# A change to a kernel

A Trainium2 kernel in raw Bass. Each change is traced through the code before it is run; then its result is given, and at the end why.

## The inputs

The reference program's inputs, by name, type and shape:

~~~text
L0_attn_a_x: float32 [16, 512, 128]
L0_attn_a_Wqk: float32 [128, 256]
L0_attn_a_bqk: float32 [256]
L0_attn_a_Wv: float32 [128, 128]
L0_attn_a_bv: float32 [128]
L0_attn_a_Wn: float32 [128, 16]
L0_attn_a_bn: float32 [16]
L0_attn_a_Wo: float32 [128, 128]
L0_attn_a_bo: float32 [128]
L0_attn_b_wq: float32 [128, 128]
L0_attn_b_bq: float32 [128]
L0_attn_b_wk: float32 [128, 128]
L0_attn_b_bk: float32 [128]
L0_attn_b_wv: float32 [128, 128]
L0_attn_b_bv: float32 [128]
L0_attn_b_wo: float32 [128, 128]
L0_attn_b_bo: float32 [128]
L0_ffn_router_w: float32 [128, 16]
L0_ffn_gate_w: float32 [16, 128, 128]
L0_ffn_up_w: float32 [16, 128, 128]
L0_ffn_down_w: float32 [16, 128, 128]
~~~

## The kernel

This version passes the check below. Parts that the changes do not touch are left out, as marked.

~~~python
from contextlib import ExitStack
import concourse.bass as bass
from concourse import mybir
F32 = mybir.dt.float32
BF16 = mybir.dt.bfloat16
I32 = mybir.dt.int32
U32 = mybir.dt.uint32
ALU = mybir.AluOpType
ACT = mybir.ActivationFunctionType
AX = mybir.AxisListType
P = 128
D = 128
# ... lines 13 to 20 left out
TB = SEQ // P
# ... lines 22 to 44 left out
CALLS = B + 3
LNMAX = -(-K * CAP // UR)
def build(nc, w, out):
    ctx = ExitStack()
    with ctx:
# ... lines 50 to 86 left out
        before = sb("before", [P, P], BF16)
# ... lines 88 to 213 left out
        bank = [pb(f"bank{i}") for i in range(4)] + [pair[i // 2][:, i % 2, :] for i in range(4)]
        names = ("w_in w_in2 stacks_zero vm_zero consts0 consts1 consts2 consts3 ms0 ms1 wnr x_in0 x_in1 bias_added " + " ".join(f"{k}_{n}" for k in ("att", "ffn") for n in "xn_ready tp_done xT_ready".split()) + " stats moments rs rstd_ready "
# ... lines 216 to 220 left out
                 "slg_ready got0 got1 comb0 combined "
# ... lines 222 to 235 left out
        def each_batch(eng, body):
# ... lines 237 to 241 left out
            body(B - 2, B // 2 - 1, 0, fetch=False)
            body(B - 1, B // 2 - 1, 1, next=False, fetch=False)
        @block.sync
        def _(sp):
# ... lines 246 to 258 left out
            for h in range(2):
                sp.dma_start(xs[:, tiles_of(h), :], x_b[h]).then_inc(s[f"x_in{h}"], 16)
            def stacks(n, i, h):
# ... lines 262 to 265 left out
                for m, (cq, ck) in enumerate(PRODUCTS):
                    rows = slice(m * DH, (m + 1) * DH)
                    for stack, parts, c in ((stackq, qparts, cq), (stackk, kparts, ck)):
                        sp.dma_start(stack[h][rows, :, :], parts[h][c].rearrange("(d h) t -> d h t", h=H)).then_inc(
                            s[f"stack_in{h}"], 16)
            def x_ahead(i, h):
                sp.wait_ge(s[f"x_in{h}"], (i + 1) * 16)
                sp.dma_start(xs[:, tiles_of(2 * i + 2 + h), :], x_b[2 * i + 2 + h]).then_inc(s[f"x_in{h}"], 16)
# ... lines 274 to 338 left out
            with sp.Fori(0, B) as i:
                sp.wait_ge(s["combined"], i + 1 + B)
# ... lines 341 to 343 left out
        def _(pool):
# ... lines 345 to 397 left out
            def fetch(g, h):
# ... lines 399 to 432 left out
            def attention_a(b, u, h, last=True, next=True, fetch=True):
                if last:
                    add_bias(b - 1, b - 1, a_bo)
                if next:
# ... lines 437 to 441 left out
                if next:
# ... lines 443 to 452 left out
            fetch(0, 0)
# ... lines 454 to 456 left out
            fetch(1, 1)
            fetched(0, 1)
            def body(b, u, h, last=True, next=True, fetch_=True):
                if last:
                    add_bias(b - 1, b - 1 + B, b_bo)
                if fetch_:
                    fetch(b + 2, h)
                if next:
# ... lines 465 to 470 left out
            each_batch(pool, lambda b, u, h, last=True, next=True, fetch=True: body(b, u, h, last, next, fetch))
# ... lines 472 to 474 left out
            fetch(B, 0)
            with pool.Fori(0, B // 2 - 1) as i:
                for h in range(2):
                    fetch(2 * i + h + 1 + B, 1 - h)
                    fetched(i + B // 2, h)
            fetch(2 * B - 1, 1)
# ... lines 481 to 483 left out
        def _(act):
# ... lines 485 to 493 left out
            def apply_norm(b, n, dst, kind, q, call):
                act.wait_ge(s["rstd_ready"], call + 1)
# ... lines 496 to 523 left out
            def attention_a(b, u, h, last=True, next=True, fetch=True):
                if next:
# ... lines 526 to 528 left out
                if fetch:
# ... lines 530 to 574 left out
            def first_parts(n, k):
                act.wait_ge(s["bproj_done"], n + 1)
                act.activation(qT[:, :], bank[2][:, :], ACT.Identity, bias=cols[:, 3:4])
                act.activation(part[0][:, 0, :], bank[2][:, :], ACT.Identity, bias=cols[:, 3:4])
                act.activation(kTs[k][:, :], bank[3][:, :], ACT.Identity, bias=cols[:, 4:5])
                act.activation(part[1][:, 0, :], bank[3][:, :], ACT.Identity, bias=cols[:, 4:5]).then_inc(s["first_parts"], 1)
            def selected_exp(b):
                act.wait_ge(s["aneg_done"], b + 1)
                act.activation(aexp[:, :], bank[1][:, :], ACT.Exp, bias=aneg[:, 0:1], scale=SCALE,
                               accum_out=asum[:, 0:1]).then_inc(s["aexp_done"], 1)
            def largest(b):
                act.wait_ge(s["mT_done"], b + 1)
                act.activation(mT[:, :], bank[0][0:H, :], ACT.Copy, scale=SCALE).then_inc(s["mTs_done"], 1)
            def turned_exp(b):
                act.wait_ge(s["aeT_done"], b + 1)
                act.activation(aexpT[:, :], bank[0][:, :], ACT.Copy).then_inc(s["aeT_ready"], 1)
            def finish(b):
                turned(b + B, "ffn", xfT)
                route_exp(b + B)
            def body(b, u, h, last=True, next=True, fetch=True):
                if last:
                    largest(b - 1)
                if next:
                    turned(b + 1 + B, "att", xnT, bank[2])
                    first_parts(b + 1, 1 - h)
                if last:
                    selected_exp(b - 1)
                if next:
                    second_parts(b + 1 + B)
                if last:
                    turned_exp(b - 1)
                    apply_norm(b - 1, b - 1 + B, xnf[1 - h], "ffn", 0, b + 2 + CALLS)
                if fetch:
                    apply_norm(b + 2, b + 2 + B, xna, "att", int(last), b + 2 + CALLS)
                if last:
                    finish(b - 1)
            apply_norm(0, B, xna, "att", 0, CALLS)
            turned(B, "att", xnT, bank[2])
            first_parts(0, 0)
            second_parts(B)
            apply_norm(1, B + 1, xna, "att", 0, CALLS + 1)
            each_batch(act, body)
            largest(B - 1)
            selected_exp(B - 1)
            turned_exp(B - 1)
            apply_norm(B - 1, 2 * B - 1, xnf[1], "ffn", 0, B + 2 + CALLS)
            finish(B - 1)
            experts(1)
        @block.vector
        def _(dve):
            dve.sem_inc(s["y_ready"], 1)
            for t in (*stackq, *stackk):
                last = dve.memset(t[STACK:P, :, :], 0.0)
            last.then_inc(s["stacks_zero"], 1)
            dve.wait_ge(s["consts2"], 1)
# ... lines 630 to 642 stand in the diff
                    last = dve.bn_aggr(mv[:, j, :], st[:, j, :])
                last.then_inc(s["moments"], 1)
                dve.wait_ge(s["moments"], call + 1)
                dve.tensor_scalar(lnv[:, 0:W], mv[:, 0:W, 1], EPS, None, ALU.add).then_inc(s["rs"], 1)
                dve.tensor_scalar(lnh[:, 0:W], mv[:, 0:W, 1], EPS, -0.5, ALU.add, ALU.mult)
# ... lines 648 to 654 stand in the diff
                    dve.wait_ge(s["rs"], call * 11 + 3 + 3 * r)
                    dve.tensor_tensor(lnu[:, 0:W], lnt[:, 0:W], lnh[:, 0:W], ALU.mult).then_inc(s["rs"], 1)
# ... lines 657 to 665 stand in the diff
                dve.tensor_reduce(lmax[:, :], lg, AX.X, ALU.max).then_inc(s["lmax_done"], 1)
                dve.wait_ge(s["lmax_done"], g + 1)
                dve.tensor_tensor(lsub[:, :, :], lg, lmax[:, :].unsqueeze(2).to_broadcast([P, TB, E]),
                                  ALU.subtract).then_inc(s["lsub_done"], 1)
            def route_top(g):
                dve.wait_ge(s["lexp_done"], g + 1)
                settle(dve)
                for j in range(TB):
                    last = dve.max(top8[:, j, :], lexp[:, j, :])
                last.then_inc(s["top_done"], 1)
                dve.tensor_reduce(lsum[:, :], lexp[:, :, :], AX.X, ALU.add).then_inc(s["lsum_done"], 1)
                dve.wait_ge(s["top_done"], g + 1)
                settle(dve)
                for j in range(TB):
                    last = dve.max_index(top8i[:, j, :], top8[:, j, :], lexp[:, j, :])
                last.then_inc(s["topi_done"], 1)
                dve.wait_ge(s["lsum_done"], g + 1)
                dve.reciprocal(linv[:, :], lsum[:, :]).then_inc(s["linv_done"], 1)
                dve.wait_ge(s["topi_done"], g + 1)
                dve.tensor_copy(topf[:, :, :], top8i[:, :, 0:K]).then_inc(s["topf_done"], 1)
                dve.wait_ge(s["linv_done"], g + 1)
                dve.tensor_tensor(topw[:, :, :], top8[:, :, 0:K], linv[:, :].unsqueeze(2).to_broadcast([P, TB, K]), ALU.mult)
                dve.wait_ge(s["topf_done"], g + 1)
                for k in range(K):
                    last = dve.tensor_tensor(oneh[:, :, k, :], eiota[:, :].unsqueeze(1).to_broadcast([P, TB, E]),
                                             topf[:, :, k:k + 1].to_broadcast([P, TB, E]), ALU.is_equal)
                last.then_inc(s["oneh_done"], 1)
                dve.wait_ge(s["oneh_done"], g + 1)
                dve.tensor_reduce(ohnew[:, :], oneh[:, :, :, :].rearrange("p t k e -> p (k e) t"), AX.X,
                                  ALU.add).then_inc(s["ohnew_done"], 1)
                dve.tensor_scalar(sbase[:, :, :], topf[:, :, :], float(SPAN), None, ALU.mult).then_inc(s["sbase_done"], 1)
            def route_rows(b, g, h, at):
                dve.wait_ge(s["rank_done"], g + 1)
                dve.tensor_tensor(rkoh[:, :, :], at[:, P:2 * P].rearrange("p (t e) -> p t e", e=E),
                                  oneh[:, :, :, :].rearrange("p t k e -> p (t k) e"), ALU.mult).then_inc(s["rkoh_done"], 1)
                dve.wait_ge(s["ohnew_done"], g + 1)
                dve.tensor_tensor(ohsum[:, :], ohsum[:, :], ohnew[:, :], ALU.add).then_inc(s["ohsum_done"], 1)
                dve.wait_ge(s["rkoh_done"], g + 1)
                dve.tensor_reduce(rank[:, :, :].rearrange("p t k -> p (t k)"), rkoh[:, :, :], AX.X, ALU.add).then_inc(s["rk_done"], 1)
                dve.wait_ge(s["rk_done"], g + 1)
                dve.tensor_scalar(keep[:, :, :], rank[:, :, :], float(CAP), None, ALU.is_lt)
                dve.tensor_tensor(soff[:, :, :], rank[:, :, :], ksign[:, :, :], ALU.mult).then_inc(s["soff_done"], 1)
                dve.wait_ge(s["sbase_done"], g + 1)
                dve.wait_ge(s["soff_done"], g + 1)
                dve.scalar_tensor_tensor(out=sval[:, :, :], in0=sbase[:, :, :], scalar=float(-UNSENT), in1=soff[:, :, :],
                                         op0=ALU.add, op1=ALU.add).then_inc(s["sval_done"], 1)
                dve.tensor_tensor(wts[:, bass.ds(b * TB * K, TB * K)].rearrange("p (t k) -> p t k", k=K),
                                  topw[:, :, :], keep[:, :, :], ALU.mult)
                dve.wait_ge(s["sval_done"], g + 1)
                dve.tensor_tensor(sgo[:, :, :], sval[:, :, :], kbase[:, :, :], ALU.add).then_inc(s["sgo_done"], 1)
                dve.wait_ge(s["sgo_done"], g + 1)
                dve.tensor_tensor(soff[:, :, :], sgo[:, :, :], keep[:, :, :], ALU.mult).then_inc(s["keep_done"], 1)
                dve.wait_ge(s["keep_done"], g + 1)
                dve.tensor_scalar(sli[h][:, :].rearrange("p (t k) -> p t k", k=K), soff[:, :, :], float(UNSENT), None,
                                  ALU.add).then_inc(s["slots_ready"], 1)
                dve.tensor_copy(expt[:, bass.ds(b * TB * K, TB * K)].rearrange("p (t k) -> p t k", k=K), topf[:, :, :])
                dve.tensor_scalar(sent[:, bass.ds(b * TB * K, TB * K)].rearrange("p (t k) -> p t k", k=K),
                                  soff[:, :, :], float(UNSENT), None, ALU.add).then_inc(s["w_ready"], 1)
            dve.wait_ge(s["w_in"], 16 * 13)
            def scaled_q(b, h):
                dve.wait_ge(s["einv_ready"], b + 1)
                dve.wait_ge(s["q_done"], b + 1)
                dve.scalar_tensor_tensor(out=qTs[h][:, :], in0=bank[0][:, :], scalar=cols[:, 0:1], in1=einv[:, :],
                                         op0=ALU.add, op1=ALU.mult).then_inc(s["qT_ready"], 1)
            def k_and_v(b, h, half):
                dve.wait_ge(s["kv_done"], 2 * b + half + 1)
                dve.tensor_tensor(toks[h][:, 2 * half:2 * half + 2, :], bank[3][:, :].rearrange("p (t n) -> p t n", t=2),
                                  a_kvb[:, :].unsqueeze(1).to_broadcast([P, 2, 2 * D]), ALU.add).then_inc(s["tok_ready"], 1)
            def masked_scores(b, n, first):
                if not (first and n < 4):
                    dve.wait_ge(s["pv_done"], b * UA + n - 3)
                dve.wait_ge(s["sc_done"], b * UA + n + 1)
                dve.tensor_tensor(pT[n % 4][:, :, :], bank[4 + n % 4].rearrange("p (j t) -> p j t", j=GH),
                                  causal[:, :].unsqueeze(1).to_broadcast([P, GH, P]), ALU.mult).then_inc(s["pT_ready"], 1)
            def masked_state(b, c):
                dve.wait_ge(s["state_done"], b * (TB - 1) + c + 1)
                dve.tensor_tensor(stm[c % 2][:, :].rearrange("p (h d) -> p h d", h=H),
                                  bank[2][:, 0:D].rearrange("p (h d) -> p h d", h=H),
                                  headof[:, :].unsqueeze(2).to_broadcast([P, H, DH]), ALU.mult).then_inc(s["stm_ready"], 1)
            def residual_a(b):
                dve.wait_ge(s["bias_added"], b + 1)
                dve.wait_ge(s["o_done"], b + 1)
                xb = xs[:, tiles_of(b), :]
                dve.tensor_tensor(xb, xb, bank[0][:, :].rearrange("p (t d) -> p t d", t=TB), ALU.add).then_inc(s["x1_ready"], 1)
                dve.wait_ge(s["x1_ready"], b + 1)
            def attention_a(b, u, h, last=True, next=True, fetch=True):
                for n in range(UA):
                    masked_scores(b, n, not last)
                    if n % NG == 2 and n // NG < TB - 1:
                        masked_state(b, n // NG)
                    if next and n == 2:
# ... lines 757 to 773 stand in the diff
            dve.wait_ge(s["x_in0"], 16)
            norm(0, 0)
            scaled_q(0, 0)
            for half in range(2):
                k_and_v(0, 0, half)
            dve.wait_ge(s["x_in1"], 16)
            norm(1, 1)
            each_batch(dve, attention_a)
            b = B - 1
            residual_a(b)
            norm(B + 2, b)
            route_max(b, bank[0])
            route_top(b)
            route_rows(b, b, 1, bank[0])
            def tables(layer):
                n = [layer * 17]
                def link(ins):
                    n[0] += 1
                    ins.then_inc(s["tb"], 1)
                    dve.wait_ge(s["tb"], n[0])
                def wide(t):
                    return t[:, :]
                tc = unitcol[:, 0:1].to_broadcast([P, E])
                dve.wait_ge(s["counts_done"], layer + 1)
                link(dve.tensor_scalar(cnt[:, :, :], bank[1][:, 0:K * E].rearrange("p (k e) -> p k e", k=K),
                                       float(CAP), None, ALU.min))
                dve.tensor_tensor(tailf[:, :], ebase[:, :], cnt[:, 1, :], ALU.add)
                link(dve.tensor_tensor(ntok[:, :], cnt[:, 0, :], cnt[:, 1, :], ALU.add))
                link(dve.tensor_tensor(over[:, :, :], ntok[:, :].unsqueeze(2).to_broadcast([P, E, LNMAX]),
                                       mstep[:, :].unsqueeze(1).to_broadcast([P, E, LNMAX]), ALU.is_gt))
                link(dve.tensor_reduce(ntile[:, :], over[:, :, :], AX.X, ALU.add))
                link(dve.tensor_tensor_scan(tend[:, :], ones[:, 0:E], ntile[:, :], 0.0, ALU.mult, ALU.add))
                link(dve.tensor_tensor(tstart[:, :], tend[:, :], ntile[:, :], ALU.subtract))
                dve.tensor_tensor(past[:, :], tc, wide(tend), ALU.is_ge)
                dve.tensor_tensor(reached[:, :], tc, wide(tstart), ALU.is_ge)
                link(dve.scalar_tensor_tensor(out=rowof[:, :], in0=tstart[:, :], scalar=float(-UR), in1=ebase[:, :],
                                              op0=ALU.mult, op1=ALU.add))
                dve.tensor_tensor(here[:, :], reached[:, :], past[:, :], ALU.subtract)
                dve.tensor_reduce(texp[:, :], past[:, :], AX.X, ALU.add)
                link(dve.tensor_tensor(rowof[:, :], rowof[:, :], cnt[:, 0, :], ALU.subtract))
                dve.tensor_reduce(hsum[:, :], here[:, :], AX.X, ALU.add)
                dve.tensor_scalar(texpc[:, :], texp[:, :], float(E - 1), None, ALU.min)
                dve.tensor_scalar(tlin[:, :], unitcol[:, :], float(UR), float(-DUMMY), ALU.mult, ALU.add)
                link(dve.tensor_tensor(toff[:, :], here[:, :], wide(rowof), ALU.mult))
                dve.tensor_reduce(toffs[:, :], toff[:, :], AX.X, ALU.add)
                link(dve.tensor_tensor(tlin2[:, :], tlin[:, :], hsum[:, :], ALU.mult))
                link(dve.scalar_tensor_tensor(out=trow[:, :], in0=tlin2[:, :], scalar=float(DUMMY), in1=toffs[:, :],
                                              op0=ALU.add, op1=ALU.add))
                dve.tensor_copy(tails[0:1, :], tailf[0:1, :]).then_inc(s["tables"], 1)
                dve.wait_ge(s["table_done"], layer + 1)
                dve.tensor_copy(table[0:1, :], bank[1][0:1, 0:2 * UNITS]).then_inc(s["tables"], 1)
                dve.memset(ohsum[:, :], 0.0)
                dve.wait_ge(s["w_ready"], B * (layer + 1))
                link(dve.tensor_tensor(whose[:, :, :], expt[:, :].unsqueeze(2).to_broadcast([P, NT * K, E]),
                                       eiota[:, :].unsqueeze(1).to_broadcast([P, NT * K, E]), ALU.is_equal))
                link(dve.tensor_tensor(whose[:, :, :], whose[:, :, :], rowof[:, :].unsqueeze(1).to_broadcast([P, NT * K, E]),
                                       ALU.mult))
                dve.tensor_scalar(kept[:, :], sent[:, :], float(DUMMY), None, ALU.is_lt)
# ... lines 832 to 870 left out
            def add_second(b, h, g):
                dve.wait_ge(s["comb0"], g + 1)
                add_choice(b, h, 1, s["combined"])
# ... lines 874 to 899 left out
                dve.tensor_tensor(idg[:, :, :], headrow[:, :, :], m8f[:, :].unsqueeze(1).to_broadcast([H, H, SLOTU]),
                                  ALU.mult).then_inc(s["idg_done"], 1)
            def selections(b):
                dve.wait_ge(s["idx_done"], b + 1)
                dve.tensor_copy(idc[:, :], bank[1][:, P:P + 1]).then_inc(s["idc_done"], 1)
                dve.tensor_tensor(selT[:, :, :], bank[1][:, 0:P].unsqueeze(1).to_broadcast([P, TB, P]),
                                  tokcol[:, :].unsqueeze(2).to_broadcast([P, TB, P]), ALU.is_equal)
                dve.wait_ge(s["idc_done"], b + 1)
                dve.tensor_scalar(sel[:, :], tokrow[:, :], idc[:, 0:1], None, ALU.is_equal).then_inc(s["sel_done"], 1)
            def selected_q(b):
                dve.wait_ge(s["qsel_done"], b + 1)
                dve.tensor_tensor(qsel[:, :].rearrange("p (h u) -> p h u", h=H), bank[0][:, 0:P].rearrange("p (h u) -> p h u", h=H),
                                  headof[:, :].unsqueeze(2).to_broadcast([P, H, SLOTU]), ALU.mult).then_inc(s["qsel_ready"], 1)
            def selected_max(b):
                dve.wait_ge(s["att_done"], b + 1)
                dve.tensor_reduce(amax[:, :], bank[1][:, :], AX.X, ALU.max).then_inc(s["amax_done"], 1)
                dve.wait_ge(s["amax_done"], b + 1)
                dve.tensor_scalar(aneg[:, :], amax[:, :], -SCALE, None, ALU.mult).then_inc(s["aneg_done"], 1)
            def context(b):
                dve.wait_ge(s["aexp_done"], b + 1)
                dve.reciprocal(ainv[:, :], asum[:, :]).then_inc(s["ainv_done"], 1)
                dve.wait_ge(s["cx_done"], b + 1)
                dve.tensor_tensor(cxm[:, :], bank[1][:, 0:P], block8[:, :], ALU.mult).then_inc(s["cx_ready"], 1)
            def context_out(b):
                dve.wait_ge(s["cw_done"], b + 1)
                dve.wait_ge(s["ainv_done"], b + 1)
                dve.tensor_scalar(cwo[:, :], bank[0][:, 0:D], ainv[:, 0:1], None, ALU.mult).then_inc(s["cw_ready"], 1)
            def residual(b):
                dve.wait_ge(s["bias_added"], b + B + 1)
                dve.wait_ge(s["bo_done"], b + 1)
                xb = xs[:, tiles_of(b), :]
                dve.tensor_tensor(xb, xb, bank[1][:, :].rearrange("p (t d) -> p t d", t=TB), ALU.add).then_inc(s["x1_ready"], 1)
                dve.wait_ge(s["x1_ready"], b + B + 1)
            def body(b, u, h, last=True, next=True, fetch=True):
                for n in range(PAIRS):
                    largest(b, h, n)
                    if fetch and n == 0:
                        indices(b + 2, h)
                    if last and n == 2:
                        top_queries(b - 1)
                    if last and n == 4:
                        selections(b - 1)
                    if last and n == 7:
                        selected_q(b - 1)
                    if last and n == 10:
                        selected_max(b - 1)
                    if last and n == 15:
                        context(b - 1)
                    if fetch and n == 16:
                        add_first(b + 2, h, b + 2)
                    if fetch and n == 17:
                        add_second(b + 2, h, b + 2)
                    if last and n == 17:
                        context_out(b - 1)
                    if next and n == 18:
# ... lines 955 to 969 stand in the diff
            add_second(0, 0, 0)
            dve.wait_ge(s["combined"], 1)
            norm(CALLS, 0)
            add_first(1, 1, 1)
            add_second(1, 1, 1)
            q_and_v(0, 0)
            dve.wait_ge(s["combined"], 2)
            norm(CALLS + 1, 1)
            each_batch(dve, body)
            b = B - 1
            top_queries(b)
            selections(b)
            selected_q(b)
            selected_max(b)
            context(b)
            context_out(b)
            residual(b)
            norm(B + 2 + CALLS, b)
            route_max(b + B, bank[1])
            route_top(b + B)
            route_rows(b, b + B, 1, bank[1])
            tables(1)
            experts(1)
            dve.wait_ge(s["w_ready"], 2 * B)
            indices(0, 0)
            with dve.Fori(0, B // 2 - 1) as i:
                for h in range(2):
                    indices(2 * i + h + 1, 1 - h)
                    add_first(2 * i + h, h, 2 * i + h + B)
                    add_second(2 * i + h, h, 2 * i + h + B)
            indices(B - 1, 1)
            for h in range(2):
                add_first(B - 2 + h, h, 2 * B - 2 + h)
                add_second(B - 2 + h, h, 2 * B - 2 + h)
        @block.tensor
        def _(pe):
            def turn(n, kind, src, dst=bank[0]):
                pe.wait_ge(s[kind + "_xn_ready"], n + 1)
                for j in range(TB):
                    last = pe.transpose(dst[:, j * P:(j + 1) * P], src[:, j, :], ident[:, :])
                last.then_inc(s[kind + "_tp_done"], 1)
            def logits(g, lg):
                pe.wait_ge(s["ffn_xT_ready"], g + 1)
                for j in range(TB):
                    last = pe.matmul(lg[:, j * E:(j + 1) * E], xfT[:, j * P:(j + 1) * P], rt_w[:, :], start=True, stop=True)
                last.then_inc(s["logits_done"], 1)
            def ranks(g, lg):
                pe.wait_ge(s["oneh_done"], g + 1)
                KE = K * E
                rk = lg[:, P:2 * P]
                pe.matmul(rk.rearrange("p (t n) -> p t n", n=KE), onesb[:, :],
                          ohsum[:, :].unsqueeze(1).to_broadcast([P, TB, KE]), start=True, stop=False)
                for j in range(TB - 1):
                    pe.matmul(lg[:, P + (j + 1) * KE:2 * P].rearrange("p (t n) -> p t n", n=KE), onesb[:, :],
                              oneh[:, j, :, :].rearrange("p k e -> p (k e)").unsqueeze(1).to_broadcast([P, TB - 1 - j, KE]),
# ... lines 1025 to 1044 left out
                    t = 2 * half + j
                    last = pe.matmul(bank[3][:, j * 2 * D:(j + 1) * 2 * D], xnT[:, t * P:(t + 1) * P], a_wkv[:, :],
                                     start=True, stop=True)
                last.then_inc(s["kv_done"], 1)
            def scores_a(b, h, n, first):
                c, g = n // NG, n % NG
                if not (first and n < 4):
                    pe.wait_ge(s["pT_ready"], b * UA + n - 3)
                for j in range(GH):
                    last = pe.matmul(bank[4 + n % 4][:, j * P:(j + 1) * P], stackk[h][:, GH * g + j, c * P:(c + 1) * P],
                                     stackq[h][:, GH * g + j, c * P:(c + 1) * P], start=True, stop=True)
                last.then_inc(s["sc_done"], 1)
            def state(b, h, c):
                if c:
                    pe.wait_ge(s["stm_ready"], b * (TB - 1) + c)
                else:
                    pe.wait_ge(s["tok_ready"], 2 * b + 2)
                pe.matmul(bank[2][:, 0:D], toks[h][:, c, 0:D], toks[h][:, c, D:2 * D], start=(c == 0), stop=True,
                          skip_group_check=True).then_inc(s["state_done"], 1)
            def values(b, h, n):
                c, g = n // NG, n % NG
                if g == 0 and c:
                    pe.wait_ge(s["stm_ready"], b * (TB - 1) + c)
                    pe.matmul(bank[1][:, c * P:(c + 1) * P], stm[(c - 1) % 2][:, :], qTs[h][:, c * P:(c + 1) * P],
                              start=True, stop=False, skip_group_check=True)
                pe.wait_ge(s["pT_ready"], b * UA + n + 1)
                pe.wait_ge(s["vm_ready"], b * TB + c + 1)
                for j in range(GH):
                    last = pe.matmul(bank[1][32 * g:32 * g + 32, c * P:(c + 1) * P],
                                     vm[:, c, j * P + 32 * g:j * P + 32 * g + 32], pT[n % 4][:, j, :],
                                     start=(c == 0 and j == 0), stop=(j == GH - 1), skip_group_check=True)
                last.then_inc(s["pv_done"], 1)
            def out_a(b):
                pe.wait_ge(s["ctxT_ready"], b + 1)
                for j in range(TB):
                    last = pe.matmul(bank[0][:, j * D:(j + 1) * D], ctxT[:, j * P:(j + 1) * P], a_wo[:, :], start=True, stop=True)
                last.then_inc(s["o_done"], 1)
            def attention_a(b, u, h, last=True, next=True, fetch=True):
                pe.wait_ge(s[f"stack_in{h}"], (u + 1) * 32 * len(PRODUCTS))
                for n in range(UA):
                    scores_a(b, h, n, not last)
                    if next and n == 0:
                        turn(b + 1, "att", xna, bank[3])
                    if next and n == 1:
                        project_nq(b + 1)
                    if next and n == 2:
                        project_k(b + 1)
                    if n == 2 and last:
                        pe.wait_ge(s["ctxT_ready"], b)
                    if n >= 2:
                        values(b, h, n - 2)
                    if n % NG == 1 and n // NG < TB - 1:
                        state(b, h, n // NG)
                    if last and n == 3:
                        if next:
                            pe.wait_ge(s["qT_ready"], b + 2)
# ... lines 1101 to 1113 stand in the diff
            turn(0, "att", xna, bank[3])
            project_nq(0)
            project_k(0)
            for half in range(2):
                project_kv(0, half)
            each_batch(pe, attention_a)
            b = B - 1
            out_a(b)
            turn(b, "ffn", xnf[1])
            logits(b, bank[0])
            ranks(b, bank[0])
            def tables(layer):
                pe.wait_ge(s["ohsum_done"], B * (layer + 1))
                pe.matmul(bank[1][:, 0:K * E], onesb[:, :], ohsum[:, :], start=True, stop=True).then_inc(s["counts_done"], 1)
                pe.wait_ge(s["tb"], 17 * layer + 11)
                for n, src in enumerate((trow, texpc)):
                    last = pe.matmul(bank[1][0:1, n * UNITS:(n + 1) * UNITS], src[:, 0:1], ident[:, 0:UNITS], start=True, stop=True)
                last.then_inc(s["table_done"], 1)
            def experts(layer):
                base = layer * GROUPS
                pe.wait_ge(s["tables"], 2 * (layer + 1))
                pe.wait_ge(s["w_in2"], 16 * 13)
                def turn_x(g, r, i):
                    pe.wait_ge(s[f"xe_in{r}"], (i + 1 + layer * (GROUPS // NX)) * 16 * GU)
                    for j in range(GT):
                        last = pe.transpose(bank[0][:, j * P:(j + 1) * P], xe[r][:, j, :], ident[:, :])
                    last.then_inc(s["xe_tp"], 1)
                def experts_of(g):
                    return [pe.value_load(table[0:1, bass.ds(g * GU + u + UNITS, 1)], min_val=0, max_val=E - 1) for u in range(GU)]
                def gate_up(g, h, ex):
                    pe.wait_ge(s["xeT_ready"], g + 1 + base)
                    for j in range(GT):
                        last = pe.matmul(bank[3 + 2 * h + j // 2][:, j % 2 * 2 * D:(j % 2 + 1) * 2 * D], xeT[h][:, j, :],
                                         gu_w[:, bass.ds(ex[j // UT], 1), :].rearrange("p a n -> p (a n)"), start=True, stop=True)
                    last.then_inc(s["gu_done"], 1)
                def turn_h(g, h):
                    pe.wait_ge(s["hid_done"], g + 1 + base)
                    pe.wait_ge(s["hidT_ready"], g + base + 1)
                    for j in range(GT):
                        last = pe.transpose(bank[1][:, j * P:(j + 1) * P], hid[h][:, j, :], ident[:, :])
                    last.then_inc(s["hid_tp"], 1)
                def down(g, h, ex):
                    pe.wait_ge(s["hidT_ready"], g + 2 + base)
                    pe.wait_ge(s["y_ready"], g + base + 1)
                    for j in range(GT):
                        last = pe.matmul(bank[7][:, j * D:(j + 1) * D], hidT[h][:, j, :],
                                         dn_w[:, bass.ds(ex[j // UT], 1), :].rearrange("p a n -> p (a n)"), start=True, stop=True)
                    last.then_inc(s["y_done"], 1)
                def stage(g, r, i, known, edge=None):
                    h = r % 2
                    ex = experts_of(g)
                    if edge is None or edge >= 2:
                        done = known[r - 2] if r >= 2 else experts_of(g - 2)
                    known.append(ex)
                    gate_up(g, h, ex)
                    if edge is None or edge < GROUPS - 1:
# ... lines 1170 to 1213 left out
            def spread_indices(b):
                pe.wait_ge(s["idg_done"], b + 1)
                idr = idg[:, :, :].rearrange("h a u -> h (a u)")
                pe.matmul(bank[1][:, 0:P], ones[0:H, :], idr, start=True, stop=True)
                pe.matmul(bank[1][:, P:P + 1], idr, ones[0:H, 0:1], start=True, stop=True).then_inc(s["idx_done"], 1)
            def select_q(b, h):
                pe.wait_ge(s["sel_done"], b + 1)
                pe.wait_ge(s["btok_ready"], b + 1)
                for t in range(TB):
                    last = pe.matmul(bank[0][:, 0:P], toks[h][:, t, 0:D], selT[:, t, :], start=(t == 0), stop=(t == TB - 1))
                last.then_inc(s["qsel_done"], 1)
            def selected_scores(b, h):
                pe.wait_ge(s["qsel_ready"], b + 1)
                pe.matmul(bank[1][:, :], qsel[:, :], kTs[h][:, :], start=True, stop=True).then_inc(s["att_done"], 1)
            def turn_exp(b):
                pe.wait_ge(s["aexp_done"], b + 1)
                for t in range(TB):
                    last = pe.transpose(bank[0][:, t * P:(t + 1) * P], aexp[:, t * P:(t + 1) * P], ident[:, :])
                last.then_inc(s["aeT_done"], 1)
            def context(b, h):
                pe.wait_ge(s["aeT_ready"], b + 1)
                for t in range(TB):
                    last = pe.matmul(bank[1][:, 0:P], toks[h][:, t, D:2 * D], aexpT[:, t * P:(t + 1) * P], start=(t == 0), stop=(t == TB - 1))
                last.then_inc(s["cx_done"], 1)
            def context_out(b):
                pe.wait_ge(s["cx_ready"], b + 1)
                pe.matmul(bank[0][:, 0:D], cxm[:, :], b_wo[:, :], start=True, stop=True).then_inc(s["cw_done"], 1)
            def scatter_context(b):
                pe.wait_ge(s["cw_ready"], b + 1)
                for t in range(TB):
                    last = pe.matmul(bank[1][:, t * D:(t + 1) * D], sel[:, t * P:(t + 1) * P], cwo[:, :], start=True, stop=True)
                last.then_inc(s["bo_done"], 1)
            def body(b, u, h, last=True, next=True, fetch=True):
                pe.wait_ge(s[f"stack_in{h}"], (u + 1 + B // 2) * 32 * len(PRODUCTS))
                for n in range(PAIRS):
                    scores(b, h, n, not last)
                    if last and n == 0:
                        turn_largest(b - 1, 1 - h)
                    if last and n == 3:
                        spread_indices(b - 1)
                    if last and n == 6:
                        select_q(b - 1, 1 - h)
                    if next and n == 7:
                        turn(b + 1 + B, "att", xna, bank[2])
                    if last and n == 8:
                        selected_scores(b - 1, 1 - h)
                    if next and n == 9:
                        project(b + 1)
                    if last and n == 12:
                        turn_exp(b - 1)
                    if last and n == 14:
                        context(b - 1, 1 - h)
                    if last and n == 16:
                        context_out(b - 1)
                    if next and n == 16:
# ... lines 1269 to 1279 stand in the diff
            turn(B, "att", xna, bank[2])
            project(0)
            project_tokens(0)
            each_batch(pe, body)
            b = B - 1
            turn_largest(b, 1)
            spread_indices(b)
            select_q(b, 1)
            selected_scores(b, 1)
            turn_exp(b)
            context(b, 1)
            context_out(b)
            scatter_context(b)
            turn(b + B, "ffn", xnf[1])
            logits(b + B, bank[1])
            ranks(b + B, bank[1])
            tables(1)
            experts(1)
_NAMES = {"x": "L0_attn_a_x", "a_Wv": "L0_attn_a_Wv", "a_bv": "L0_attn_a_bv",
          "a_Wn": "L0_attn_a_Wn", "a_Wo": "L0_attn_a_Wo", "a_bo": "L0_attn_a_bo",
          "b_bv": "L0_attn_b_bv", "b_bo": "L0_attn_b_bo",
          "f_router": "L0_ffn_router_w", "f_gate": "L0_ffn_gate_w", "f_up": "L0_ffn_up_w", "f_down": "L0_ffn_down_w"}
_SPREAD = {"b_wqT": "L0_attn_b_wq", "b_wkT": "L0_attn_b_wk", "b_bq": "L0_attn_b_bq", "b_bk": "L0_attn_b_bk"}
_TURNED = {"b_wvT": "L0_attn_b_wv", "b_woT": "L0_attn_b_wo"}
def kernel(**inputs):
    import numpy as np
    import concourse.bacc as bacc
    from concourse.bass_utils import run_bass_kernel_spmd
    arrays = {n: np.ascontiguousarray(inputs[src]) for n, src in _NAMES.items()}
    for n, src in _TURNED.items():
        arrays[n] = np.ascontiguousarray(np.asarray(inputs[src]).T)
    for n, src in _SPREAD.items():
        a = np.asarray(inputs[src])
        a = np.moveaxis(a.reshape((H, DH) + a.shape[1:]), 0, 1).reshape(a.shape)
        arrays[n] = np.ascontiguousarray(a.T)
    for n, src in (("a_Wqk", "L0_attn_a_Wqk"), ("a_bqk", "L0_attn_a_bqk")):
        a = np.asarray(inputs[src])
        arrays[n] = np.ascontiguousarray(np.moveaxis(a.reshape(a.shape[:-1] + (2, H, DH)), -1, -2).reshape(a.shape))
    arrays["a_bnr"] = np.tile(np.asarray(inputs["L0_attn_a_bn"]), DH)
    nc = bacc.Bacc("TRN2", target_bir_lowering=False, num_devices=1)
    w = {n: nc.dram_tensor("in_" + n, a.shape, mybir.dt.from_np(a.dtype), kind="ExternalInput").ap() for n, a in arrays.items()}
    out = nc.dram_tensor("out", (B, SEQ, D), F32, kind="ExternalOutput").ap()
    build(nc, w, out)
    r = run_bass_kernel_spmd(nc, [{"in_" + n: a for n, a in arrays.items()}], core_ids=[0])
    return r.results[0]["out"]
~~~

## The check

Each version is built for the chip and then run in the instruction-level simulator with its race detector on. The run must end, and the outputs must be finite and agree with the reference within bounds. A version can fail by a data race, a semaphore race, a deadlock, NaN or inf, wrong values, a read of memory that it has not written, or a refusal by the build. The simulator fills memory that was never written with NaN and refuses most reads of bytes that still belong to an earlier tile.

## Change 1, to the kernel above

~~~diff
--- before.py
+++ after.py
@@ -630,13 +630,13 @@
             dve.tensor_reduce(headof[:, :], headpos[:, :, :], AX.X, ALU.add)
             dve.tensor_reduce(inhead[:, :], block8[:, :].rearrange("p (g j d) -> p j g d", g=NG, j=GH)[:, :, :, 0],
                               AX.X, ALU.add).then_inc(s["consts3"], 1)
-            def norm(call, *batches):
-                W = len(batches) * TB
+            def row_stats(call, batches):
                 settle(dve)
                 for q, b in enumerate(batches):
                     for j in range(TB):
                         last = dve.bn_stats(st[:, q * TB + j, :], xs[:, b * TB + j, :])
                 last.then_inc(s["stats"], 1)
+            def row_moments(call, W):
                 dve.wait_ge(s["stats"], call + 1)
                 settle(dve)
                 for j in range(W):
@@ -648,7 +648,8 @@
                 dve.wait_ge(s["rs"], call * 11 + 1)
                 dve.tensor_scalar(lny[0][:, 0:W].bitcast(I32), lnv[:, 0:W].bitcast(I32), -0.5, float(0x5f3759df),
                                   ALU.mult, ALU.add).then_inc(s["rs"], 1)
-                for r in range(3):
+            def newton(call, W, steps):
+                for r in steps:
                     y, z = lny[r % 2], (lny[1 - r % 2] if r < 2 else rstd)
                     dve.wait_ge(s["rs"], call * 11 + 2 + 3 * r)
                     dve.tensor_tensor(lnt[:, 0:W], y[:, 0:W], y[:, 0:W], ALU.mult).then_inc(s["rs"], 1)
@@ -657,9 +658,23 @@
                     dve.wait_ge(s["rs"], call * 11 + 4 + 3 * r)
                     dve.scalar_tensor_tensor(out=z[:, 0:W], in0=lnu[:, 0:W], scalar=1.5, in1=y[:, 0:W],
                                              op0=ALU.add, op1=ALU.mult).then_inc(s["rs"], 1)
+            def row_shift(call, W):
                 dve.wait_ge(s["rs"], call * 11 + 11)
                 dve.scalar_tensor_tensor(out=nmr[:, 0:W], in0=mv[:, 0:W, 0], scalar=-1.0, in1=rstd[:, 0:W],
                                          op0=ALU.mult, op1=ALU.mult).then_inc(s["rstd_ready"], 1)
+            def norm(call, *batches, parts=range(5)):
+                W = len(batches) * TB
+                if 0 in parts:
+                    row_stats(call, batches)
+                if 1 in parts:
+                    row_moments(call, W)
+                if 2 in parts:
+                    newton(call, W, (0,))
+                if 3 in parts:
+                    newton(call, W, (1,))
+                if 4 in parts:
+                    newton(call, W, (2,))
+                    row_shift(call, W)
             def route_max(g, at):
                 lg = at[:, 0:TB * E].rearrange("p (t e) -> p t e", e=E)
                 dve.wait_ge(s["logits_done"], g + 1)
@@ -757,17 +772,18 @@
                         scaled_q(b + 1, 1 - h)
                     if last and n == 4:
                         residual_a(b - 1)
-                    if n == 4:
-                        if fetch:
-                            dve.wait_ge(s[f"x_in{h}"], 16 * (u + 2))
-                        norm(b + 2, *([b - 1] if last else []), *([b + 2] if fetch else []))
+                    if fetch and n == 4:
+                        dve.wait_ge(s[f"x_in{h}"], 16 * (u + 2))
+                    if 4 <= n < 8:
+                        norm(b + 2, *([b - 1] if last else []), *([b + 2] if fetch else []),
+                             parts=((0,), (1,), (2,), (3, 4))[n - 4])
                     if next and n == 6:
                         k_and_v(b + 1, 1 - h, 0)
-                    if next and n == 8:
+                    if next and n == 10:
                         k_and_v(b + 1, 1 - h, 1)
-                    if last and n == 9:
+                    if last and n == 11:
                         route_max(b - 1, bank[0])
-                    if last and n == 11:
+                    if last and n == 12:
                         route_top(b - 1)
                     if last and n == 14:
                         route_rows(b - 1, b - 1, 1 - h, bank[0])
@@ -955,15 +971,15 @@
                         q_and_v(b + 1, 1 - h)
                     if last and n == 19:
                         residual(b - 1)
-                    if n == 19:
-                        if fetch:
-                            dve.wait_ge(s["combined"], b + 3)
-                        norm(b + 2 + CALLS, *([b - 1] if last else []), *([b + 2] if fetch else []))
-                    if last and n == 23:
+                    if fetch and n == 19:
+                        dve.wait_ge(s["combined"], b + 3)
+                    if 19 <= n < 24:
+                        norm(b + 2 + CALLS, *([b - 1] if last else []), *([b + 2] if fetch else []), parts=(n - 19,))
+                    if last and n == 27:
                         route_max(b - 1 + B, bank[1])
-                    if last and n == 25:
+                    if last and n == 28:
                         route_top(b - 1 + B)
-                    if last and n == 28:
+                    if last and n == 30:
                         route_rows(b - 1, b - 1 + B, 1 - h, bank[1])
             indices(1, 1)
             add_first(0, 0, 0)
@@ -1101,13 +1117,13 @@
                         out_a(b - 1)
                     if next and n == 5:
                         project_kv(b + 1, 0)
-                    if next and n == 7:
+                    if next and n == 8:
                         project_kv(b + 1, 1)
-                    if last and n == 7:
+                    if last and n == 9:
                         turn(b - 1, "ffn", xnf[1 - h])
-                    if last and n == 8:
+                    if last and n == 10:
                         logits(b - 1, bank[0])
-                    if last and n == 13:
+                    if last and n == 14:
                         ranks(b - 1, bank[0])
                 values(b, h, UA - 2)
                 values(b, h, UA - 1)
@@ -1269,11 +1285,11 @@
                         project_tokens(b + 1)
                     if last and n == 18:
                         scatter_context(b - 1)
-                    if last and n == 21:
+                    if last and n == 25:
                         turn(b - 1 + B, "ffn", xnf[1 - h])
-                    if last and n == 22:
+                    if last and n == 26:
                         logits(b - 1 + B, bank[1])
-                    if last and n == 27:
+                    if last and n == 29:
                         ranks(b - 1 + B, bank[1])
             pe.wait_ge(s["zeroed_k"], 1)
             pe.wait_ge(s["zeroed_q"], 1)
~~~

### Trace

1. The hunks in order.
- DVE `norm` is cut into `row_stats`, `row_moments`, `newton(call, W, steps)` and `row_shift`. Buffers: `st`, `mv`, `lnv`, `lnh`, `lny`, `lnt`, `lnu`, `rstd`, `nmr`. Semaphores: `stats`, `moments`, `rs`, `rstd_ready`.
- A new `norm(..., parts=range(5))` dispatches them.
- DVE `attention_a`: the norm is spread over n = 4..7, `k_and_v` half 1 moves 8→10, `route_max` 9→11, `route_top` 11→12.
- DVE `body`: the norm is spread over n = 19..23, `route_max` 23→27, `route_top` 25→28, `route_rows` 28→30.
- PE `attention_a`: `project_kv(.,1)` 7→8, `turn` ffn 7→9, `logits` 8→10, `ranks` 13→14. Banks 0 and 3.
- PE `body`: `turn` 21→25, `logits` 22→26, `ranks` 27→29. Banks 0 and 1.

2. Counts inside the split norm. Increments of `rs` per call: `lnv` 1, `lny[0]` 2, then three per Newton step, so 5, 8, 11. The waits are `call * 11 + 1`, then `+2+3r`, `+3+3r`, `+4+3r`, and `+11` in `row_shift`. For call 2 these are 23, then 24/25/26, 27/28/29, 30/31/32, then 33; each is met by the instruction just before. `steps` of (0,), (1,), (2,) keep r: r=0 goes lny[0]→lny[1], r=1 goes lny[1]→lny[0], r=2 goes lny[0]→`rstd`. `W` is passed to every piece but `row_stats`, which takes the batches. Nothing is lost.

3. Are all five parts traced once per call? In `attention_a` the tuple gives n=4:(0,), 5:(1,), 6:(2,), 7:(3,4). In `body`, `parts=(n - 19,)` gives 0..4 over n = 19..23. The list of batches uses only `last` and `fetch`, constant through one body. For b=0 it is [2]; in the middle [b-1, b+2]; for B-2 and B-1 only [b-1]. Prologue and epilogue use the default `range(5)`. The call numbers 0, 1, b+2, B+2 fill 0..B+2, matching `CALLS = B + 3`.

4. Does work between the parts overwrite a scratch buffer? The printed functions that now intervene (`masked_scores`, `masked_state`, `k_and_v`, `context`) write `pT`, `stm`, `toks`, `cxm`, never `st`, `mv` or `ln*`. The Trainium skill's vector engine page warns that a same-engine read after write needs a semaphore. The reads of `lnv`, `lny`, `lnt`, `lnu`, `rstd` and `mv` wait on `stats`, `moments` or `rs`. `lnh` has no increment of its own, but it precedes the `lny[0]` instruction, whose increment gates the Newton step, with more instructions and semaphore waits before its use. Distance only grew. `settle` still stands before the `bn_stats` and `bn_aggr` groups.

5. Can `rstd` or `nmr` be overwritten while ACT still reads the previous call's values? Both are written at n=7 instead of n=4. For call b+2, the previous reader makes `att_xn_ready` for b+1, which PE's `turn(b + 1, "att", ...)` awaits at n=0, and DVE passed `scaled_q(b + 1)` behind that projection. The write is later in the same chain, so the protection that existed at n=4 is inherited. The ffn reader of call b+1 fed `turn`/`logits`/`route_max` of the previous iteration, which DVE awaited.

6. The source `xs`: part 0 follows `residual_a(b - 1)`, which ends by waiting `x1_ready`, and follows the `x_in` wait at n=4. In `body` it follows `residual` and `combined >= b+3`, the latter raised through `add_second` at n=17. Only part 0 reads `xs`, and it kept its place.

7. Sizes. `bank[..]` rearranged with t=TB, d=128 over 512 columns gives TB = 4; `32 * g` over the partitions and GH*P = 512 give NG = 4, GH = 4, so H = 16 and UA = 16. Positions 12 and 14 exist. Does `body` reach n = 30? `PAIRS` is left out; 16 heads by 4 token tiles are 64 units of one bank, and a `pair` holds two, giving 32. Position 30 then exists, though this is inferred from the banks.

8. Is there a cycle in `attention_a`? DVE n=7 needs `sc_done` for 7 and `pv_done` for n-3, values index 4, which PE issues at n=6. None needs the norm on printed lines. PE n=8 `project_kv(.,1)` follows half 0, which DVE consumes at n=6. DVE `k_and_v` half 1 at n=10 needs only PE n=8. PE `turn` at 9 needs `ffn_xn_ready`, behind DVE n=7. `logits` at PE 10 feeds `route_max` at DVE 11, and `masked_scores(11)` needs scores 11, which lies beyond `logits` and so is reachable. `ranks` at the end of PE 14 waits `oneh_done`, from DVE n=12. `route_top` needs `lexp_done`, from ACT after `lsub_done` at n=11. PE n=14 before `ranks` needs `pT_ready` 13, given at DVE 12 before `route_top`. `route_rows` at DVE 14 waits `rank_done`; `masked_scores(14)` before it needs scores 14, issued before `ranks`. No cycle.

9. One ACT question: could ACT hold something PE needs by n=7 behind its `rstd_ready` wait? The order of ACT's `attention_a` is largely left out; its `next` work is printed first, before `fetch`. In `body` the printed order puts `first_parts` and `second_parts` before `apply_norm`. The hidden lines do not show the rest.

10. Bank 3: `k_and_v` half 1 now reads it at DVE n=10. The next writer is `turn(b + 2, "att", xna, bank[3])` in the following iteration. Before it, PE's `values(b, h, UA - 1)` awaited `pT_ready` 16(b+1), raised by `masked_scores(15)`, behind the read in DVE's in-order queue. Ordered. `state` waits `tok_ready` 2b+2 for its own batch, raised an iteration earlier.

11. Bank 0: `turn` at PE 9 waits `ffn_xn_ready`, which follows `residual_a`'s read. `logits` waits `ffn_xT_ready`, after ACT's evacuation. `ranks` waits `oneh_done`, after both DVE reads of the logits. `route_rows` reads at n=14, before `masked_scores(15)`; the same `pT_ready` wait covers it. The skill's PSUM page makes any two engines on one bank and quadrant collide; each handover here has a wait.

12. `body`. Suppose PE may run two pairs ahead of `largest`. `residual` at DVE 19 needs `scatter_context` at PE 18. `rstd_ready` comes at DVE 23, before PE's `turn` at 25; PE scores 23, 24 do not need that norm. `logits` at 26 precedes `route_max` at 27; `route_top` at 28 precedes `ranks` at 29, and `largest` 28 needs only scores 28. `route_rows` at 30 waits `rank_done` from 29, and scores 30 come after it without circularity.

13. Bank 1 in `body`: `logits` follows `residual`'s read through the norm and `turn`. `spread_indices(b)` writes it next iteration after `idg_done`, from `top_queries` at DVE n=2, behind `route_rows` in the queue. Bank 0's `turn` at 25 follows `context_out`'s read at DVE 17, again through the norm. Closed.

14. Weighing. The riskiest access is the later `k_and_v` half 1 read of bank 3, closed by `pe.wait_ge(s["pT_ready"], b * UA + n + 1)`. The residual doubts are the hidden ACT order and `PAIRS`. Every printed producer still precedes its consumer, and the split is count-exact, so the forecast is a pass.

Verdict before the run: it passes the check (chance of passing: 87 in 100).

### Result

The version passed the check.

## Why change 1 passed

A near version failed with a data race:

~~~text
PsumBankConflict: PSUM bank conflict (core 0): PE WRITE(bank0) and the earlier DVE READ(bank0) both use PSUM bank 4, partitions 0-31, and nothing orders them: the earlier instruction is DVE instruction #165 and engine PE is only synchronized with DVE instructions through #164.
Prior Instruction I-4065 : DVE TensorTensor wait:S[rank_done]>=R[DVE_tmp_3771] out=[dt.float32@rkoh_set:[[128, 128], [1, 128]]] in=[dt.float32@bank0_set+128:[[512, 128], [1, 128]], dt.bfloat16@oneh_set:[[128, 128], [1, 128]]] op=AluOpType.mult  update:S[rkoh_done]++1
[cut]
~~~

From that version to this one:

~~~diff
--- before.py
+++ after.py
@@ -775,15 +775,16 @@
                     if fetch and n == 4:
                         dve.wait_ge(s[f"x_in{h}"], 16 * (u + 2))
-                    if 4 <= n < 9:
-                        norm(b + 2, *([b - 1] if last else []), *([b + 2] if fetch else []), parts=(n - 4,))
+                    if 4 <= n < 8:
+                        norm(b + 2, *([b - 1] if last else []), *([b + 2] if fetch else []),
+                             parts=((0,), (1,), (2,), (3, 4))[n - 4])
                     if next and n == 6:
                         k_and_v(b + 1, 1 - h, 0)
                     if next and n == 10:
                         k_and_v(b + 1, 1 - h, 1)
+                    if last and n == 11:
+                        route_max(b - 1, bank[0])
                     if last and n == 12:
-                        route_max(b - 1, bank[0])
-                    if last and n == 13:
                         route_top(b - 1)
-                    if last and n == 15:
+                    if last and n == 14:
                         route_rows(b - 1, b - 1, 1 - h, bank[0])
             dve.wait_ge(s["x_in0"], 16)
@@ -979,5 +980,5 @@
                     if last and n == 28:
                         route_top(b - 1 + B)
-                    if last and n == 31:
+                    if last and n == 30:
                         route_rows(b - 1, b - 1 + B, 1 - h, bank[1])
             indices(1, 1)
@@ -1119,9 +1120,9 @@
                     if next and n == 8:
                         project_kv(b + 1, 1)
+                    if last and n == 9:
+                        turn(b - 1, "ffn", xnf[1 - h])
                     if last and n == 10:
-                        turn(b - 1, "ffn", xnf[1 - h])
-                    if last and n == 11:
                         logits(b - 1, bank[0])
-                    if last and n == 15:
+                    if last and n == 14:
                         ranks(b - 1, bank[0])
                 values(b, h, UA - 2)
@@ -1289,5 +1290,5 @@
                     if last and n == 26:
                         logits(b - 1 + B, bank[1])
-                    if last and n == 30:
+                    if last and n == 29:
                         ranks(b - 1 + B, bank[1])
             pe.wait_ge(s["zeroed_k"], 1)
~~~

The easiest place to break is the last DVE read of bank 0 in `attention_a`, the `rkoh` product in `route_rows`. Here it runs at `if last and n == 14`, so `masked_scores(15)` comes after it on DVE. `route_rows` also waits on its own `rkoh_done` before going on, so the read is complete by then. PE's `values(b, h, UA - 1)` waits `pe.wait_ge(s["pT_ready"], b * UA + n + 1)`, that is 16(b+1), which `masked_scores(15)` raises. Every later PE write of bank 0 is therefore behind the read.

The near version ran `route_rows` at `n == 15`, after `masked_scores(15)`, with `ranks` at PE `n == 15`. That same wait then covered DVE only up to the instruction before the product. The message says so: the reader is I-4065, waiting `rank_done` and updating `rkoh_done`, DVE #165, and PE is synchronized only through #164, likely `masked_scores(15)`. The message does not name the PE writer; it is likely the next batch's query projection, whose lines are left out.

The rule is the message's: accesses of one bank and partitions by two engines need an order. The PSUM page agrees that a write by TensorE against a VectorE read in one bank and quadrant collides. The line `if last and n == 14` before `route_rows` is unchanged from the passing kernel; `ranks` moved from 13 to 14 still precedes it by `rank_done`.

On a chip. No chip run of this version is shown, and a pass in the simulator leaves that open.

The trace in hindsight. The forecast was right. Step 11 decided it: "`route_rows` reads at n=14, before `masked_scores(15)`" names the order whose loss made the near version fail. Step 14 ranked the bank 3 read as riskiest; the near run failed in bank 0.

Step 4 is false in listing "`context`" among functions that intervene: it runs at n=15, before the parts at 19 to 23; there `largest` intervenes. Step 8 is false in "values index 4, which PE issues at n=6": at DVE n=7 the wait is for a count of b*UA+4, met by index 3, issued at n=5. Step 2 is false in "each is met by the instruction just before": the wait for 23 stands after `lnh` and is met by `lnv` before it, and between parts `masked_scores` or `largest` now stands in between. None of these changes the finding.

Step 8's `project_kv` order, step 9's ACT order and step 7's `PAIRS` rested on left-out lines or inference; the pass settles them for the simulator only.

To carry over. When pipeline stages are shifted by loop position, check that the last read of a shared PSUM bank still precedes, on its own queue, the instruction whose increment the next writer's engine waits for.
